# A change to a kernel

A Trainium2 kernel in raw Bass for eight cores. Each change is traced through the code before it is run; then its result is given, and at the end why.

## The inputs

The reference program's inputs, by name, type and shape, before any split over the cores:

~~~text
x: float32 [32, 100, 512]
ctx_4096: float32 [32, 1444, 512]
L0_attn_attn_qkvw: float32 [512, 1536]
L0_attn_attn_qkvb: float32 [1536]
L0_attn_attn_ow: float32 [512, 512]
L0_attn_attn_ob: float32 [512]
L0_xattn_wq: float32 [512, 512]
L0_xattn_wk: float32 [128, 512]
L0_xattn_wv: float32 [128, 512]
L0_xattn_wo: float32 [512, 512]
L0_xattn_ln_w: float32 [512]
L0_ffn_gate_wq: int32 [1792, 512]
L0_ffn_gate_scale: float32 [1792]
L0_ffn_up_wq: int32 [1792, 512]
L0_ffn_up_scale: float32 [1792]
L0_ffn_down_wq: int32 [512, 1792]
L0_ffn_down_scale: float32 [512]
~~~

## The kernel

This version passes the check below. Parts that the changes do not touch are left out, as marked.

~~~python
from contextlib import ExitStack
import concourse.bass as bass
from concourse import mybir
F32 = mybir.dt.float32
F32R = mybir.dt.float32r
I32 = mybir.dt.int32
ALU = mybir.AluOpType
ACT = mybir.ActivationFunctionType
AX = mybir.AxisListType
CORES, ALL_BATCHES = 8, 32
BATCH, SEQ, HID = ALL_BATCHES // CORES, 100, 512
TOK = BATCH * SEQ
CTX = 1444
HEADS, HD = 32, 16
KV = 8
REP = HEADS // KV
FFN = 1792
EARLY = 12
P = 128
CH = HID // P
EPS = 1e-5
SCALE = 0.25
VW = HD + 1
UN = [484, 480, 480]
UNITS = len(UN)
U0 = [sum(UN[:u]) for u in range(UNITS)]
UT = 4
KTN = [UN[k // UT] // UT for k in range(UNITS * UT)]
KT = len(KTN)
K0 = [sum(KTN[:k]) for k in range(KT)]
KTW, UW = max(KTN), max(UN)
TERMS = 3
STACK = TERMS * HD
PAIRS = 2
# ... lines 35 to 50 stand in the diff
        nc.tensor.matmul(out, ah, bh, start=first and n == 0, stop=False)
        nc.tensor.matmul(out, ah, bl, start=False, stop=False)
        last = nc.tensor.matmul(out, al, bh, start=False, stop=end and n == len(lhs) - 1)
    return last
# ... lines 55 to 87 stand in the diff
        done = nc.tensor.matmul(out[0:UNITS * REST, 0:UR], rest_queries[:, at:at + UNITS * REST], keys[:, R0[unit]:R0[unit] + UR],
                                start=unit == 0, stop=unit == UNITS - 1)
    return done
# ... lines 91 to 99 left out
    def bank(self, name):
        return self.uses[name] % self.banks
# ... lines 102 to 108 left out
def encode_schedule():
# ... lines 110 to 209 left out
    maxima(TAIL[4])
    steps += [("ctx_turned", BATCH * UNITS - 1), ("normed_turned", b)]
# ... lines 212 to 218 stand in the diff
    CTX_UNITS = BATCH * UNITS
    HALF_HEADS = HEADS // 2
    QUADS = HALF_HEADS // 4
    QUAD = (0, 2, 1, 3)
# ... lines 223 to 225 left out
    with ExitStack() as ctx:
        def sb(name, shape, dt):
            return ctx.enter_context(nc.sbuf_tensor("e_" + name, shape, dt))
        def sem(name):
            return ctx.enter_context(nc.semaphore("e_" + name))
# ... lines 231 to 234 left out
        ident = sb("ident", [P, P], F32)
        zeros = sb("zeros", [1, P], F32)
# ... lines 237 to 245 left out
        otok = sb("otok", [SEQ, HID], F32)
        hn = otok
# ... lines 248 to 254 stand in the diff
        stats = sb("stats", [SEQ, 6], F32)
        mv = sb("mv", [SEQ, 2], F32)
# ... lines 257 to 268 left out
        ps_s = ctx.enter_context(nc.psum_tensor("e_ps_s", [P, 4, 512], F32))
        ps_x = ctx.enter_context(nc.psum_tensor("e_ps_x", [P, 2, 512], F32))
# ... lines 271 to 302 left out
        x_read = [sem(f"x_read{i}") for i in range(2)]
        rsum_done = sem("rsum_done")
        oT_high = sem("oT_high")
# ... lines 306 to 318 left out
        kst0_ready = sem("kst0_ready")
        qst0_ready = sem("qst0_ready")
# ... lines 321 to 327 stand in the diff
        pieces = [wqkv[:, :, HID:2 * HID], wqkv[:, :, 0:HID], wqkv[:, :, 2 * HID:3 * HID], wout, wqT]
        before = [None, None, ("keys", CH - 1), ("queries", CH - 1), ("values", BATCH - 1)]
        first_use = {("keys", 0): 0, ("queries", 0): 1, ("values", 0): 2, ("project", 0): 3, ("early_queries", 0): 4}
# ... lines 331 to 338 left out
        def in_bank(head):
            chunk, rest = divmod(head, 8)
# ... lines 341 to 343 left out
        def highs(n):
# ... lines 345 to 353 left out
        def _(sp):
# ... lines 355 to 370 left out
            for h in range(2):
                rows = slice(2 * h, 2 * h + 2)
# ... lines 373 to 390 left out
            for step, *at in schedule:
# ... lines 392 to 410 left out
                elif step == "early_keys":
# ... lines 412 to 414 left out
                    load_key_stacks(nc.sync, kst0, kparts[0], 0, kst0_in)
                elif step == "early_queries" and at[0] == CH - 1:
                    for m in range(CH):
                        wait_read(sp, ("early_queries", m))
                    for part, q in enumerate((q0_h, q0_l)):
# ... lines 420 to 431 stand in the diff
            for i in range(2):
                sp.wait_ge(x1_sent[i], 16 * (BATCH // 2))
                sp.wait_ge(kp_sent[i], 2 * 16 * (CTX_UNITS // 2))
        @block.tensor
        def _(pe):
            def use(step):
                i = ring.bank(step)
                if ring.before(step) > 0:
                    pe.wait_ge(x_read[i], ring.before(step))
                return ps_x[:, i, :], x_full[i]
# ... lines 442 to 445 left out
            def features(step, slot, tokens=slice(0, TOK), chunks=range(CH)):
                out, full = use(step)
# ... lines 448 to 452 left out
            def hidden(step, left, slot):
                out, full = use(step)
                triple(nc, out[0:SEQ, :], left, [(w_h[:, slot, c, :], w_l[:, slot, c, :]) for c in range(CH)]).then_inc(full, 1)
            def turn_rows(step, src):
                out, full = use(step)
                for c in range(CH):
                    done = nc.tensor.transpose(out[:, c * SEQ:(c + 1) * SEQ], src[:, c * P:(c + 1) * P], ident[0:SEQ, 0:SEQ])
                done.then_inc(full, 1)
            def scores(b, n):
# ... lines 462 to 467 left out
                for two in range(2):
                    for m in range(2):
                        for r in range(2 * two, 2 * two + 2):
                            rows = slice(32 * r, 32 * r + 32)
                            done = nc.tensor.matmul(ps_s[0:SEQ, r, m * 2 * SEQ:(m + 1) * 2 * SEQ], qT[rows, 2 * n + m, batch(b)],
                                                    kdiag[rows, 2 * n + m, :, batch(b)], start=True, stop=True)
                    done.then_inc(s_full, 1)
            def turn(step):
# ... lines 476 to 478 left out
                out, full = use(step)
                for c in range(4):
                    done = nc.tensor.transpose(out[0:SEQ, c * SEQ:(c + 1) * SEQ], prob[:, n, in_bank(4 * QUAD[j] + c), :], ident[0:SEQ, 0:SEQ])
                done.then_inc(full, 1)
            def weigh(b, n, j):
# ... lines 484 to 487 left out
                for c in range(4):
                    done = nc.tensor.matmul(ps_o[32 * c:32 * c + VW, j, :], vself[:, b, HALF_HEADS * n + 4 * QUAD[j] + c, :],
# ... lines 490 to 515 left out
            def turn_values(step):
# ... lines 517 to 519 left out
                out, full = use(step)
                for t in range(UT):
                    done = nc.tensor.transpose(out[0:w, t * P:(t + 1) * P], vT[:, t * w:(t + 1) * w], ident[:, :])
# ... lines 523 to 526 left out
            for s in schedule:
# ... lines 528 to 560 left out
                elif step == "max":
                    if at[0] == 0:
                        pe.wait_ge(kst0_in, 16 * KST_DMAS)
                        pe.wait_ge(qst0_in, 16 * QST_DMAS)
                    _, pair, tile, unit = maximum(at[0])
# ... lines 566 to 574 stand in the diff
                    ctx_keys(*at)
                elif step == "ctx_values":
# ... lines 577 to 580 left out
        def _(act):
            def weights(piece, *half):
                slot = piece % 2
# ... lines 584 to 595 left out
            for s in schedule:
# ... lines 597 to 599 left out
                elif step == "inputs":
                    rows = slice(2 * at[0], 2 * at[0] + 2)
# ... lines 602 to 666 left out
        def _(dve):
# ... lines 668 to 705 left out
            for s in schedule:
# ... lines 707 to 771 left out
                elif step == "normed_turned":
                    dve.wait_ge(hT_high, at[0] + 1)
                    nc.vector.tensor_tensor(xT_l[:, :, batch(at[0])], tokens4(ps_x[:, ring.bank(s), :]),
                                            xT_h[:, :, batch(at[0])].bitcast(F32), ALU.subtract).then_inc(x_read[ring.bank(s)], 1)
                elif step == "early_queries":
                    m = at[0]
                    dve.wait_ge(q0_high, m + 1)
                    nc.vector.scalar_tensor_tensor(q0_l[:, m, :], ps_x[:, ring.bank(s), 0:SEQ], SCALE, q0_h[:, m, :].bitcast(F32),
                                                   ALU.mult, ALU.subtract).then_inc(x_read[ring.bank(s)], 1)
                elif step == "max":
                    n = at[0]
                    _, pair, tile, unit = maximum(n)
# ... lines 784 to 809 stand in the diff
            identity(nc, pool, ident[:, :], zeroed).then_inc(const_done, 1)
            nc.gpsimd.memset(vself[:, :, :, HD:VW], 1.0).then_inc(const_done, 1)
            nc.gpsimd.memset(vaug[:, :, :, :, HD:VW], 1.0).then_inc(const_done, 1)
# ... lines 813 to 815 left out
            for step, *at in schedule:
                if step == "split":
                    n = at[0]
                    u, c = divmod(n, CH)
# ... lines 820 to 831 left out
                elif step == "ctx_read":
                    u = at[0]
                    w = UN[u % UNITS]
# ... lines 835 to 837 left out
                    nc.gpsimd.tensor_tensor(kp_l[:, u % 2, 0:w], kp_l[:, u % 2, 0:w], kp_h[:, u % 2, 0:w].bitcast(F32),
                                            ALU.subtract).then_inc(kp_low, 1)
                elif step == "early_keys":
                    pool.wait_ge(w_split, 2 * len(pieces) + 1)
                    nc.gpsimd.memset(kst0[:, :, :].bitcast(F32), 1.0).then_inc(kst0_ready, 1)
# ... lines 843 to 849 stand in the diff
                    nc.gpsimd.memset(kst1[:, :, :].bitcast(F32), 1.0).then_inc(kst1_ones, 1)
                elif step == "scores" and at[1] == 1:
# ... lines 852 to 854 left out
                    nc.gpsimd.tensor_tensor(xb[:, b % 2, :], xb[:, b % 2, :], bout_b[:, :], ALU.add).then_inc(xb_done, 1)
# ... lines 856 to 867 left out
class FeedMemory:
    STAGES = 4
    HOLD = 4
    def __init__(self, nc, ctx):
        def sb(name, shape, dt):
            return ctx.enter_context(nc.sbuf_tensor("f_" + name, shape, dt))
# ... lines 874 to 891 left out
def feed_forward(nc, y, down_h, raw, lows, x2, x2T_h, x2T_l, gate_h, up_h, low_flag, gate_in, gscale, up_in, uscale, down_in, dscale, y_out):
    def build(m, ctx, minus_half, eps):
        def sb(name, shape, dt):
            return ctx.enter_context(nc.sbuf_tensor("f_" + name, shape, dt))
        def sem(name):
            return ctx.enter_context(nc.semaphore("f_" + name))
        TILES = FFN // P
        PIECES = 3
        STAGES = m.STAGES
        HOLD = m.HOLD
# ... lines 902 to 905 left out
        UNITS = [(tile, 0, BATCH - 1) for tile in range(PRE)] + [(tile, BATCH - 1, BATCH) for tile in range(PRE)]
# ... lines 907 to 1188 left out
def attend(nc, vaug, kst0, kst1, qst0, qrest0, kst1_in, kst1_ones, first_mrow_in, xT_h, xT_l, wq_h, wq_l, qparts, kparts, x1_in, wo, gate_in, up_in, down_in, size_scratch, x2, x2T_h, x2T_l, gate_h, up_h, low_flag, feed):
    with ExitStack() as ctx:
        def sb(name, shape, dt):
            return ctx.enter_context(nc.sbuf_tensor("c_" + name, shape, dt))
        def sem(name):
            return ctx.enter_context(nc.semaphore("c_" + name))
        HH = GROUPS * REP
        SLOTS = 3
        STEPS = PARTS * KT
        LEAD = 5
        AHEAD = 8
        QB = 2
        TILES = FFN // P
        PIECES = [("wo", c, None) for c in range(CH)] + [(kind, tile, src) for tile in range(TILES) for kind, src in
# ... lines 1203 to 1213 left out
        MX = 3
        with ExitStack() as before:
# ... lines 1216 to 1231 stand in the diff
        oT_h = sb("oT_h", [P, CH, SEQ], F32R)
        oT_l = sb("oT_l", [P, CH, SEQ], F32R)
# ... lines 1234 to 1245 left out
        size_col = sb("size_col", [P, 1], F32)
        size_row = sb("size_row", [1, P], F32)
# ... lines 1248 to 1254 stand in the diff
        zeroed = sem("zeroed")
        const_done = sem("const_done")
        q_zeroed = [sem(f"q_zeroed{b}") for b in range(QB)]
        k_ones = [None, kst1_ones] + [sem(f"k_ones{i}") for i in range(2, SLOTS)]
        kst_in = [sem("kst_in0"), kst1_in] + [sem(f"kst_in{i}") for i in range(2, SLOTS)]
        f_full = sem("f_full")
        q_high = sem("q_high")
        q_sent = sem("q_sent")
        qst_in = [sem(f"qst_in{b}") for b in range(QB)]
        mx_full = sem("mx_full")
# ... lines 1265 to 1271 stand in the diff
        mrow_in = sem("mrow_in")
        st_full = [sem(f"st_full{i}") for i in range(PAIRS)]
# ... lines 1274 to 1278 left out
        oT_full = sem("oT_full")
        oT_high = sem("oT_high")
        proj_full = sem("proj_full")
# ... lines 1282 to 1287 left out
        x2T_full = sem("x2T_full")
        x2T_high = sem("x2T_high")
# ... lines 1290 to 1299 left out
        def taken_by(s):
            if s < KT - LEAD:
                return MAXIMA + AHEAD + max(0, -(-(s + 1) * (MAXIMA - AHEAD) // (KT - LEAD)))
            return min(PARTS * MAXIMA, MAXIMA + -(-(s + 1 + LEAD) * MAXIMA // KT))
        def taken(s):
            return range(taken_by(s - 1), taken_by(s))
        def maxima_of(s):
            return next((h for h in range(1, PARTS) if taken_by(s - 2) < MAXIMA * (h + 1) <= taken_by(s - 1)), None)
# ... lines 1308 to 1314 stand in the diff
                parts[2] = [("out", h - 1)] + parts[2]
            if h % HALVES == 0 and h > 0 and k in AFTER:
                parts[2] = [(AFTER[k], h // HALVES - 1)] + parts[2]
            if s in (LOW_AT, FLAG_AT):
                parts[2] = parts[2] + [("low" if s == LOW_AT else "flag", 0)]
            return parts
        AFTER = {2: "o_turned", 4: "proj", 6: "norm", 7: "x2_turned"}
        NO_BANK = ("norm", "low", "flag")
        last = [("out", PARTS - 1)] + [(kind, BATCH - 1) for kind in AFTER.values()]
        first = []
# ... lines 1325 to 1329 left out
        def bank_of(use):
            return LAST_BANK if use in last else place[use] % MX
        def loads(n, slots):
            return n // slots + (n % slots > 0)
        def load_piece(queue, i):
            kind, at, src = PIECES[i]
            if kind == "wo":
                queue.dma_start(stage[:, i % STAGES, :].bitcast(F32), wo[:, at, :]).then_inc(piece_in[i % STAGES], 16)
            else:
                queue.dma_start(stage[:, i % STAGES, :], src[at]).then_inc(piece_in[i % STAGES], 16)
        block = ctx.enter_context(nc.Block())
        @block.sync
        def _(sp):
            def load_keys(h):
                b, part = divmod(h, HALVES)
# ... lines 1345 to 1356 stand in the diff
                load_query_stacks(nc.sync, qst[b % QB], qrest[b % QB], qparts, b, qst_in[b % QB])
            def load_maxima(h):
# ... lines 1359 to 1365 stand in the diff
                sp.dma_start(x1[:, :], x1_in[b]).then_inc(x1_in_sb, 16)
            def load_pieces(pieces):
# ... lines 1368 to 1371 left out
            def send_queries(m):
                sp.wait_ge(mx_read, place["features", m] + 1)
                for part, q in enumerate((q_h, q_l)):
                    sp.dma_start(qparts[part, 1:, m].rearrange("b p t -> p b t"),
# ... lines 1376 to 1404 left out
        def _(pe):
            def to_bank(use):
# ... lines 1407 to 1409 left out
                elif i >= MX:
                    pe.wait_ge(mx_read, i - MX + 1)
                return bank_of(use)
            def take_maximum(n):
                h, pair, tile, unit = maximum(n)
                b, part = divmod(h, HALVES)
                if n % MAXIMA == 0:
                    if b > 0:
                        pe.wait_ge(qst_in[b % QB], 16 * QST_DMAS * loads(b, QB))
                    pe.wait_ge(kst_in[h % SLOTS], 16 * KST_DMAS * loads(h, SLOTS))
# ... lines 1420 to 1428 stand in the diff
                at = slice(m * P, (m + 1) * P)
# ... lines 1430 to 1438 stand in the diff
                h, k = divmod(s, KT)
                if k == 0 and pair == 0:
                    if h == 0:
                        pe.wait_ge(first_mrow_in, 16 * MROW_DMAS)
                    else:
                        pe.wait_ge(mrow_in, 16 * MROW_DMAS * h)
# ... lines 1445 to 1453 stand in the diff
                b, part = divmod(h, HALVES)
                if k == 0 and h > 0:
                    pe.wait_ge(pv_read, h)
                for pair in range(PAIRS):
                    pe.wait_ge(exp_done[pair], s + 1)
                for c in range(GROUPS):
                    done = nc.tensor.matmul(ps_pv[32 * c:32 * c + VW, 0:REP * SEQ], vaug[0:KTN[k], b, k, GROUPS * part + c, :],
                                            prob[0:KTN[k], s % 2, c, :], start=k == 0, stop=k == KT - 1)
                done.then_inc(pv_done, 1)
            def turn_outputs(h):
                pe.wait_ge(pv_read, h + 1)
                bank = to_bank(("out", h))
                for i in range(REP):
                    done = nc.tensor.transpose(ps_mx[0:SEQ, bank, i * P:(i + 1) * P], oT[:, i * SEQ:(i + 1) * SEQ], ident[:, :])
                done.then_inc(o_full, 1)
            def turn_rows(step, src, full):
                bank = to_bank(step)
                for c in range(CH):
                    done = nc.tensor.transpose(ps_mx[:, bank, c * SEQ:(c + 1) * SEQ], src[:, c * P:(c + 1) * P], ident[0:SEQ, 0:SEQ])
# ... lines 1473 to 1476 left out
            def project(b):
# ... lines 1478 to 1481 left out
                triple(nc, ps_mx[0:SEQ, bank, :], [(oT_h[:, c, :], oT_l[:, c, :]) for c in range(CH)],
                       [(wo_h[:, c, :], wo_l[:, c, :]) for c in range(CH)]).then_inc(proj_full, 1)
            def turn_normed(b):
                pe.wait_ge(x2_done, b + 1)
                turn_rows(("x2_turned", b), x2[:, b, :], x2T_full)
            def nothing(at):
                pass
# ... lines 1489 to 1495 stand in the diff
                parts = step_work(s) if s < STEPS else [[]] * 4
                if s < STEPS:
                    scores(s, 0)
                for kind, at in parts[0] + parts[1]:
                    fill[kind](at)
                if s < STEPS:
                    scores(s, 1)
                for kind, at in parts[2]:
# ... lines 1504 to 1511 left out
            def x2_split():
                pe.wait_ge(mx_read, place["x2_turned", BATCH - 1] + 1)
# ... lines 1514 to 1518 left out
        def _(act):
            def read_output(h):
                act.wait_ge(pv_done, KT * (h + 1))
# ... lines 1522 to 1527 stand in the diff
                    act.wait_ge(st_full[pair], s + 1)
                    if s >= 2:
                        act.wait_ge(pv_done, s - 1)
                    nc.scalar.activation(prob[0:KTN[k], s % 2, 2 * pair:2 * pair + 2, :], ps_st[0:KTN[k], pair, :, 0:REP * SEQ],
# ... lines 1532 to 1537 stand in the diff
                        act.wait_ge(piece_kept, kept(i))
                        load_piece(nc.scalar, i + STAGES)
# ... lines 1540 to 1548 left out
        def _(dve):
            def take_maximum(n):
                h, pair, tile, unit = maximum(n)
                bank = bank_of(("max", n))
                dve.wait_ge(mx_full, n - MAXIMA + 1)
# ... lines 1554 to 1560 stand in the diff
                if n % MAXIMA == MAXIMA - 1:
# ... lines 1562 to 1569 stand in the diff
                nc.vector.tensor_scalar(q_h[:, m, SEQ:TOK], scores, SCALE, None, ALU.mult).then_inc(q_high, 1)
                dve.wait_ge(q_high, m + 1)
                nc.vector.scalar_tensor_tensor(q_l[:, m, SEQ:TOK], scores, SCALE, q_h[:, m, SEQ:TOK].bitcast(F32),
# ... lines 1573 to 1591 stand in the diff
                if h > 0:
                    dve.wait_ge(mx_read, place["out", h - 1] + 1)
                nc.vector.reciprocal(rsum[:, :].rearrange("p (i c) -> p i c", i=REP), o[:, :, :, HD]).then_inc(rsum_done, 1)
                dve.wait_ge(rsum_done, h + 1)
                b, part = divmod(h, HALVES)
                if b > 0:
                    dve.wait_ge(oT_full, b)
                nc.vector.tensor_tensor(otok[:, part].rearrange("p (c i d) -> p i c d", c=GROUPS, i=REP), o[:, :, :, 0:HD],
                                        rsum[:, :].rearrange("p (i c) -> p i c", i=REP).unsqueeze(3).to_broadcast([SEQ, REP, GROUPS, HD]),
                                        ALU.mult).then_inc(mx_read, 1)
# ... lines 1602 to 1609 stand in the diff
                if b > 0:
                    dve.wait_ge(proj_full, b)
                split_turned(("o_turned", b), oT_full, oT_high, oT_h[:, :, :], oT_l[:, :, :])
            def split_normed(b):
                tokens = slice(b * SEQ, (b + 1) * SEQ)
                if b == 0:
                    dve.wait_ge(q_sent, 2 * 16 * CH)
                split_turned(("x2_turned", b), x2T_full, x2T_high, x2T_h[:, :, tokens], x2T_l[:, :, tokens])
            def residual(b):
                dve.wait_ge(proj_full, b + 1)
# ... lines 1620 to 1648 left out
        def _(pool):
            identity(nc, pool, ident[:, :], zeroed).then_inc(const_done, 1)
            nc.gpsimd.memset(minus_half[:, :], -0.5).then_inc(const_done, 1)
# ... lines 1652 to 1662 stand in the diff
                if kind != "wo":
                    if at == 0:
                        pool.wait_ge(f_full, CH)
                    high = gate_h if kind == "gate" else up_h
                    nc.gpsimd.tensor_copy(high[:, at, :], stage[:, i % STAGES, :]).then_inc(piece_kept, 1)
# ... lines 1668 to 1671 left out
                nc.gpsimd.tensor_tensor(wo_l[:, at, :], piece, wo_h[:, at, :].bitcast(F32), ALU.subtract).then_inc(piece_kept, 1)
# ... lines 1673 to 1690 left out
def program(nc, x, xT, ctxT, wqkv, bqk, bv, wout, bout, wqT, lnw, wkvT, head_mask, wo, gate, gscale, up, uscale, down, dscale, y):
    def scratch(name, shape, dt):
        return nc.dram_tensor(name, shape, dt, kind="Internal").ap()
    x1 = scratch("x1_scratch", (BATCH, SEQ, HID), F32)
    qparts = scratch("qparts_scratch", (2, BATCH, CH, P, SEQ), F32)
    kparts = scratch("kparts_scratch", (BATCH, 2, P, CTX), F32)
    low = scratch("low_scratch", (P, 1), F32)
    with ExitStack() as ctx:
        def sb(name, shape, dt):
            return ctx.enter_context(nc.sbuf_tensor(name, shape, dt))
# ... lines 1701 to 1703 left out
        vaug = sb("vaug", [KTW, BATCH, KT, KV, VW], F32)
        with ExitStack() as before:
            def early(name, shape):
                return before.enter_context(nc.sbuf_tensor(name, shape, F32))
            y_sb = early("y_sb", [SEQ, BATCH, HID])
            down_h = before.enter_context(nc.sbuf_tensor("f_down_h", [P, FFN // P, HID], F32R))
        with ExitStack() as before:
            stage = early("e_stage", [P, 3, 2 * HID])
            xT_f = early("e_xT_f", [P, CH, TOK])
            bv_b = early("e_bv_b", [SEQ, HID])
            bqk_b = early("e_bqk_b", [P, 2 * CH])
# ... lines 1715 to 1728 stand in the diff
        with ExitStack() as before:
            xT_h = before.enter_context(nc.sbuf_tensor("e_xT_h", [P, CH, TOK], F32R))
            xT_l = before.enter_context(nc.sbuf_tensor("e_xT_l", [P, CH, TOK], F32R))
            w_h = before.enter_context(nc.sbuf_tensor("e_w_h", [P, 2, CH, HID], F32R))
            w_l = before.enter_context(nc.sbuf_tensor("e_w_l", [P, 2, CH, HID], F32R))
            xb = early("e_xb", [SEQ, 2, HID])
        gate_h = sb("gate_h", [P, EARLY, HID], F32R)
        up_h = sb("up_h", [P, EARLY, HID], F32R)
# ... lines 1737 to 1743 stand in the diff
        x2T_l = sb("x2T_l", [P, CH, TOK], F32R)
        low_flag = sb("low_flag", [1, 1], I32)
        attend(nc, vaug, kst0, kst1, qst0, qrest0, kst1_in, kst1_ones, mrow_in, xT_h, xT_l, w_h[:, 0], w_l[:, 0], qparts, kparts, x1, wo,
               gate, up, down, low, x2, x2T_h, x2T_l, gate_h, up_h, low_flag,
               feed_forward(nc, y_sb, down_h, raw, lows, x2, x2T_h, x2T_l, gate_h, up_h, low_flag, gate, gscale, up, uscale, down, dscale, y))
# ... lines 1749 to 1783 left out
        for core in range(CORES):
# ... lines 1785 to 1790 left out
~~~

## The check

Each version is built for the chip and then run in the instruction-level simulator with its race detector on. The run must end, and the outputs must be finite and agree with the reference within bounds. A version can fail by a data race, a semaphore race, a deadlock, NaN or inf, wrong values, a read of memory that it has not written, or a refusal by the build. The simulator fills memory that was never written with NaN and refuses most reads of bytes that still belong to an earlier tile.

## Change 1, to the kernel above

~~~diff
--- before.py
+++ after.py
@@ -35,16 +35,18 @@
 HALVES = KV // (2 * PAIRS)
 GROUPS = 2 * PAIRS
 PARTS = BATCH * HALVES
-COLS = 2 * REP * SEQ
-FULL, REST = divmod(COLS, P)
-PER_PAIR = FULL * UNITS + 1
-MAXIMA = PAIRS * PER_PAIR
+ROW = 64
+COLS = REP * SEQ
+GROUP_FULL, GROUP_REST = divmod(COLS, P)
+FULL, REST = 2 * GROUP_FULL, 2 * GROUP_REST
+PER_PAIR = FULL * UNITS
+MAXIMA = PAIRS * (PER_PAIR + 1)
 UR = CTX // UNITS + 1
 R0 = [0, UR, CTX - UR]
 REST_COLS = (2 * UNITS - 1) * REST
-MROW_DMAS = 2 * (PAIRS + 1)
+MROW_DMAS = 2 * 2 * 2
 KST_DMAS = 2 * TERMS
-QST_DMAS = 2 * TERMS + TERMS
+QST_DMAS = 2 * 2 * TERMS
 def triple(nc, out, lhs, rhs, first=True, end=True):
     last = None
     for n, ((ah, al), (bh, bl)) in enumerate(zip(lhs, rhs)):
@@ -55,33 +57,43 @@
 def load_key_stacks(queue, keys, kparts, part, loaded):
     for group in range(2):
         for r, kind in enumerate((0, 0, 1)):
-            at = STACK * group + HD * r
+            at = ROW * group + HD * r
             src = kparts[kind].rearrange("(h a g d) k -> h g d a k", h=HALVES, a=PAIRS, g=2)
             queue.dma_start(keys[at:at + HD].bitcast(F32), src[part, group]).then_inc(loaded, 16)
 def load_query_stacks(queue, queries, rest_queries, qparts, b, loaded):
     for group in range(2):
         for r, kind in enumerate((0, 1, 0)):
-            at = STACK * group + HD * r
+            at = ROW * group + HD * r
             src = qparts[kind, b].rearrange("a (g d i) t -> g d a (i t)", g=2, i=REP)[group]
-            cols = slice(group * REP * SEQ, (group + 1) * REP * SEQ)
-            queue.dma_start(queries[at:at + HD, :, cols].bitcast(F32), src).then_inc(loaded, 16)
-            if group == 1:
-                rest = rest_queries[at:at + HD, :, (UNITS - 1) * REST:UNITS * REST].bitcast(F32)
-                queue.dma_start(rest, src[:, :, REP * SEQ - REST:REP * SEQ]).then_inc(loaded, 16)
-def load_maxima_rows(queue, queries, part, high, low, loaded):
-    for r, (rows, rest) in enumerate((high, low)):
-        to = queries[2 * STACK + r:2 * STACK + r + 1, part * PAIRS:(part + 1) * PAIRS, :].bitcast(F32)
+            queue.dma_start(queries[at:at + HD, :, :].bitcast(F32), src).then_inc(loaded, 16)
+            first = (UNITS - 1) * REST + group * GROUP_REST
+            rest = rest_queries[at:at + HD, :, first:first + GROUP_REST].bitcast(F32)
+            queue.dma_start(rest, src[:, :, GROUP_FULL * P:COLS]).then_inc(loaded, 16)
+def load_maxima_rows(queue, queries, part, rows, rest, loaded):
+    for group in range(2):
+        at = ROW * group + STACK
+        to = queries[at:at + 2, part * PAIRS:(part + 1) * PAIRS, :].bitcast(F32)
         for a in range(PAIRS):
-            queue.dma_start(to[:, a, 0:FULL * P], rows[a * FULL:(a + 1) * FULL, :].bitcast(F32)).then_inc(loaded, 16)
-        queue.dma_start(to[:, :, FULL * P:COLS], rest[:, :].bitcast(F32)).then_inc(loaded, 16)
+            first = (group * PAIRS + a) * 2 * GROUP_FULL
+            queue.dma_start(to[:, a, 0:GROUP_FULL * P], rows[first:first + 2 * GROUP_FULL, :].bitcast(F32)).then_inc(loaded, 16)
+            queue.dma_start(to[:, a, GROUP_FULL * P:COLS], rest[a:a + 1, :, group * GROUP_REST:(group + 1) * GROUP_REST].bitcast(F32)
+                            ).then_inc(loaded, 16)
+def column(pair, tile):
+    group, tile = divmod(tile, GROUP_FULL)
+    return (group * PAIRS + pair) * GROUP_FULL + tile
 def maximum(n):
-    h, rest = divmod(n, MAXIMA)
-    pair, rest = divmod(rest, PER_PAIR)
-    tile, unit = divmod(rest, UNITS)
-    return h, pair, tile, unit
+    h, i = divmod(n, MAXIMA)
+    if i >= PAIRS * PER_PAIR:
+        return h, i - PAIRS * PER_PAIR, FULL, 0
+    pair, i = divmod(i, PER_PAIR)
+    i, group = divmod(i, 2)
+    tile, unit = divmod(i, UNITS)
+    return h, pair, group * GROUP_FULL + tile, unit
 def scores_to_reduce(nc, out, queries, rest_queries, keys, tile, unit):
     if tile < FULL:
-        return nc.tensor.matmul(out[:, 0:UN[unit]], queries[:, tile * P:(tile + 1) * P], keys[:, U0[unit]:U0[unit] + UN[unit]],
+        group, tile = divmod(tile, GROUP_FULL)
+        rows = slice(ROW * group, ROW * group + STACK)
+        return nc.tensor.matmul(out[:, 0:UN[unit]], queries[rows, tile * P:(tile + 1) * P], keys[rows, U0[unit]:U0[unit] + UN[unit]],
                                 start=True, stop=True)
     for unit in range(UNITS):
         at = (UNITS - 1 - unit) * REST
@@ -212,7 +224,7 @@
     assert reduced == MAXIMA
     return steps
 def encode(nc, x, xT, ctxT, wqkv, bqk, bv, wout, bout, wqT, lnw, wkvT, head_mask, stage, xT_f, bv_b, bqk_b, mask, prob, xT_h, xT_l, w_h, w_l, xb,
-           vaug, kst0, kst1, qst0, qrest0, mrow_h, mrow_l, mrest_h, mrest_l, kst1_in, kst1_ones, mrow_in, x1_out, qparts, kparts):
+           vaug, kst0, kst1, qst0, qrest0, mrow, mrest, kst1_in, kst1_ones, mrow_in, x1_out, qparts, kparts):
     schedule = encode_schedule()
     ring = Ring([s for s in schedule if s[0] in ("keys", "queries", "values", "turn", "tokens", "tokens_turned", "project",
                                                 "normed_turned", "ctx_turned", "early_queries", "max", "turn_maxima")], 2)
@@ -248,7 +260,8 @@
         oT_h = sb("oT_h", [P, CH, SEQ], F32R)
         oT_l = sb("oT_l", [P, CH, SEQ], F32R)
         q0_h, q0_l = oT_h, oT_l
-        pmax = sb("pmax", [P, PAIRS, FULL, UNITS], F32)
+        pmax = sb("pmax", [P, PAIRS * FULL, UNITS], F32)
+        nsplit = sb("nsplit", [P, 2 * PAIRS, 2, GROUP_FULL], F32R)
         prest = sb("prest", [UNITS * REST, PAIRS], F32)
         nmax = sb("nmax", [P, PAIRS * FULL], F32)
         nrest = sb("nrest", [PAIRS, REST], F32)
@@ -321,7 +334,8 @@
         kst0_in = sem("kst0_in")
         qst0_in = sem("qst0_in")
         nmax_done = sem("nmax_done")
-        mhi_done = sem("mhi_done")
+        nhigh_done = sem("nhigh_done")
+        nsplit_done = sem("nsplit_done")
         nrest_done = sem("nrest_done")
         mrest_high = sem("mrest_high")
         mrest_done = sem("mrest_done")
@@ -420,12 +434,12 @@
                         sp.dma_start(qparts[part, 0].rearrange("c p t -> p c t"), q[:, :, :].bitcast(F32)).then_inc(q0_sent, 16)
                 elif step == "load_queries":
                     sp.wait_ge(q0_sent, 2 * 16)
-                    sp.wait_ge(qst0_ready, 2)
+                    sp.wait_ge(qst0_ready, 1)
                     load_query_stacks(nc.sync, qst0, qrest0, qparts, 0, qst0_in)
                 elif step == "turn_maxima":
                     wait_read(sp, ("turn_maxima", 0))
                     sp.wait_ge(mrest_done, 1)
-                    load_maxima_rows(nc.sync, qst0, 0, (mrow_h, mrest_h), (mrow_l, mrest_l), mrow_in)
+                    load_maxima_rows(nc.sync, qst0, 0, mrow, mrest, mrow_in)
                 elif step == "second_keys":
                     sp.wait_ge(kst1_ones, 1)
                     load_key_stacks(nc.sync, kst1, kparts[0], 1, kst1_in)
@@ -566,9 +580,9 @@
                     out, full = use(s)
                     scores_to_reduce(nc, out, qst0[:, pair, :], qrest0[:, pair, :], kst0[:, pair, :], tile, unit).then_inc(full, 1)
                 elif step == "turn_maxima":
-                    pe.wait_ge(nmax_done, 1)
+                    pe.wait_ge(nsplit_done, 1)
                     out, full = use(s)
-                    nc.tensor.transpose(out[0:PAIRS * FULL, 0:P], nmax[:, :], ident[:, :])
+                    nc.tensor.transpose(out[0:2 * PAIRS * FULL, 0:P], nsplit[:, :, :, :].rearrange("p g r t -> p (g r t)").bitcast(F32), ident[:, :])
                     nc.tensor.transpose(out[0:PAIRS, P:P + UNITS * REST], prest[:, :], ident[0:UNITS * REST, 0:UNITS * REST]
                                         ).then_inc(full, 1)
                 elif step == "ctx":
@@ -784,26 +798,29 @@
                     scores = ps_x[:, ring.bank(s), :]
                     wait_full(dve, s)
                     if tile < FULL:
-                        nc.vector.reduce_max(pmax[:, pair, tile, unit:unit + 1], scores[:, 0:UN[unit]], AX.X).then_inc(x_read[ring.bank(s)], 1)
+                        nc.vector.reduce_max(pmax[:, column(pair, tile), unit:unit + 1], scores[:, 0:UN[unit]], AX.X).then_inc(x_read[ring.bank(s)], 1)
                     else:
                         nc.vector.reduce_max(prest[:, pair:pair + 1], scores[0:UNITS * REST, 0:UR], AX.X).then_inc(x_read[ring.bank(s)], 1)
                     if n == MAXIMA - 1:
                         wait_read(dve, ("max", n - 1))
                         wait_read(dve, ("max", n))
-                        nc.vector.tensor_reduce(nmax[:, :].rearrange("p (a t) -> p a t", a=PAIRS), pmax[:, :, :, :], AX.X, ALU.max,
+                        nc.vector.tensor_reduce(nmax[:, :], pmax[:, :, :], AX.X, ALU.max,
                                                 negate=True).then_inc(nmax_done, 1)
+                        dve.wait_ge(nmax_done, 1)
+                        nc.vector.tensor_copy(nsplit[:, :, 0, :], nmax[:, :].rearrange("p (g t) -> p g t", t=GROUP_FULL)).then_inc(nhigh_done, 1)
+                        dve.wait_ge(nhigh_done, 1)
+                        nc.vector.tensor_tensor(nsplit[:, :, 1, :], nmax[:, :].rearrange("p (g t) -> p g t", t=GROUP_FULL),
+                                                nsplit[:, :, 0, :].bitcast(F32), ALU.subtract).then_inc(nsplit_done, 1)
                 elif step == "turn_maxima":
-                    turned = ps_x[0:PAIRS * FULL, ring.bank(s), 0:P]
+                    turned = ps_x[0:2 * PAIRS * FULL, ring.bank(s), 0:P]
                     rest = ps_x[0:PAIRS, ring.bank(s), P:P + UNITS * REST].rearrange("p (u c) -> p c u", u=UNITS)
                     wait_full(dve, s)
-                    nc.vector.tensor_copy(mrow_h[:, :], turned).then_inc(mhi_done, 1)
                     nc.vector.tensor_reduce(nrest[:, :], rest, AX.X, ALU.max, negate=True).then_inc(nrest_done, 1)
-                    dve.wait_ge(mhi_done, 1)
                     dve.wait_ge(nrest_done, 1)
-                    nc.vector.tensor_tensor(mrow_l[:, :], turned, mrow_h[:, :].bitcast(F32), ALU.subtract).then_inc(x_read[ring.bank(s)], 1)
-                    nc.vector.tensor_copy(mrest_h[:, :], nrest[:, :]).then_inc(mrest_high, 1)
+                    nc.vector.tensor_copy(mrow[:, :], turned).then_inc(x_read[ring.bank(s)], 1)
+                    nc.vector.tensor_copy(mrest[:, 0, :], nrest[:, :]).then_inc(mrest_high, 1)
                     dve.wait_ge(mrest_high, 1)
-                    nc.vector.tensor_tensor(mrest_l[:, :], nrest[:, :], mrest_h[:, :].bitcast(F32), ALU.subtract).then_inc(mrest_done, 1)
+                    nc.vector.tensor_tensor(mrest[:, 1, :], nrest[:, :], mrest[:, 0, :].bitcast(F32), ALU.subtract).then_inc(mrest_done, 1)
         @block.gpsimd
         def _(pool):
             nc.gpsimd.memset(zeros[:, :], 0.0).then_inc(const_done, 1)
@@ -843,7 +860,6 @@
                     pool.wait_ge(in_split, 2)
                     wait_read(pool, ("queries", CH - 1))
                     wait_read(pool, ("values", BATCH - 1))
-                    nc.gpsimd.memset(qst0[:, :, :].bitcast(F32), 0.0).then_inc(qst0_ready, 1)
                     nc.gpsimd.memset(qrest0[:, :, :].bitcast(F32), 0.0).then_inc(qst0_ready, 1)
                 elif step == "second_keys":
                     wait_full(pool, ("turn", BATCH - 1, 1, QUADS - 1))
@@ -1216,16 +1232,16 @@
             memory = FeedMemory(nc, before)
         kst = [kst0, kst1] + [sb(f"kst{i}", [P, PAIRS, CTX], F32R) for i in range(2, SLOTS)]
         qst = [qst0] + [sb(f"qst{b}", [P, KV // 2, COLS], F32R) for b in range(1, QB)]
+        sb("spare1", [P, KV // 2 * COLS], F32)
         qrest = [qrest0] + [sb(f"qrest{b}", [P, KV // 2, REST_COLS], F32R) for b in range(1, QB)]
         prob = sb("prob", [KTW, 2, GROUPS, REP * SEQ], F32)
-        pmax = sb("pmax", [P, 2, PAIRS, FULL, UNITS], F32)
+        pmax = sb("pmax", [P, 2, PAIRS * FULL, UNITS], F32)
         prest = sb("prest", [UNITS * REST, 2, PAIRS], F32)
         nmax = sb("nmax", [P, PAIRS * FULL], F32)
         nrest = sb("nrest", [PAIRS, REST], F32)
-        mrow_h = sb("mrow_h", [PAIRS * FULL, P], F32R)
-        mrow_l = sb("mrow_l", [PAIRS * FULL, P], F32R)
-        mrest_h = sb("mrest_h", [PAIRS, REST], F32R)
-        mrest_l = sb("mrest_l", [PAIRS, REST], F32R)
+        nsplit = sb("nsplit", [P, 2 * PAIRS, 2, GROUP_FULL], F32R)
+        mrow = sb("mrow", [2 * PAIRS * FULL, P], F32R)
+        mrest = sb("mrest", [PAIRS, 2, REST], F32R)
         oT = sb("oT", [P, REP * SEQ], F32)
         rsum = sb("rsum", [SEQ, HH], F32)
         otok = sb("otok", [SEQ, HALVES, HID // HALVES], F32)
@@ -1248,7 +1264,8 @@
         size_most = sb("size_most", [1, 1], F32)
         ident = sb("ident", [P, P], F32)
         q_h, q_l = x2T_h, x2T_l
-        zeros = qrest0[0:1, :, :].rearrange("p a n -> p (a n)")
+        zeros = qrest0[0:1, :, :].rearrange("p a n -> p (a n)")[:, UNITS * REST:UNITS * REST + P]
+        finite = qrest0[0:1, :, :].rearrange("p a n -> p (a n)")[:, 0:COLS]
         ps_st = ctx.enter_context(nc.psum_tensor("c_ps_st", [P, PAIRS, 2, 512], F32))
         ps_mx = ctx.enter_context(nc.psum_tensor("c_ps_mx", [P, MX, 512], F32))
         ps_pv = ctx.enter_context(nc.psum_tensor("c_ps_pv", [P, 512], F32))
@@ -1265,7 +1282,8 @@
         mx_read = sem("mx_read")
         nmax_done = sem("nmax_done")
         m_full = sem("m_full")
-        mhi_done = sem("mhi_done")
+        nhigh_done = sem("nhigh_done")
+        nsplit_done = sem("nsplit_done")
         nrest_done = sem("nrest_done")
         mrest_high = sem("mrest_high")
         mrest_done = sem("mrest_done")
@@ -1308,7 +1326,7 @@
         def step_work(s):
             h, k = divmod(s, KT)
             now = [("max", n) for n in taken(s)]
-            parts = [now[0:1], now[1:2], now[2:3], now[3:]]
+            parts = [now[0:2], [], now[2:], []]
             if maxima_of(s):
                 parts[1] = parts[1] + [("turn", maxima_of(s))]
             if k == 1 and h > 0:
@@ -1345,12 +1363,14 @@
                 if h >= SLOTS:
                     for i in range(PAIRS):
                         sp.wait_ge(st_full[i], KT * (h - SLOTS + 1))
+                elif h > 1:
+                    sp.wait_ge(k_ones[h], 1)
                 load_key_stacks(nc.sync, kst[h % SLOTS], kparts[b], part, kst_in[h % SLOTS])
             def load_queries(b):
                 if b == 1:
                     sp.wait_ge(q_sent, 2 * 16 * CH)
                 if b < QB:
-                    sp.wait_ge(q_zeroed[b], 2)
+                    sp.wait_ge(q_zeroed[b], 1)
                 else:
                     for i in range(PAIRS):
                         sp.wait_ge(st_full[i], KT * HALVES * (b - QB + 1))
@@ -1359,7 +1379,7 @@
                 b, part = divmod(h, HALVES)
                 sp.wait_ge(mx_read, place["turn", h] + 1)
                 sp.wait_ge(mrest_done, h)
-                load_maxima_rows(nc.sync, qst[b % QB], part, (mrow_h, mrest_h), (mrow_l, mrest_l), mrow_in)
+                load_maxima_rows(nc.sync, qst[b % QB], part, mrow, mrest, mrow_in)
             def load_x1(b):
                 if b > 0:
                     sp.wait_ge(mx_read, place["proj", b - 1] + 1)
@@ -1420,9 +1440,8 @@
                 bank = to_bank(("max", n))
                 if n % MAXIMA == 0 and h < SLOTS:
                     pe.wait_ge(k_ones[h], 1)
-                rows = slice(0, P if b < QB else 2 * STACK)
                 at = part * PAIRS + pair
-                scores_to_reduce(nc, ps_mx[:, bank, :], qst[b % QB][rows, at, :], qrest[b % QB][rows, at, :], kst[h % SLOTS][rows, pair, :],
+                scores_to_reduce(nc, ps_mx[:, bank, :], qst[b % QB][:, at, :], qrest[b % QB][:, at, :], kst[h % SLOTS][:, pair, :],
                                  tile, unit).then_inc(mx_full, 1)
             def features(m):
                 bank = to_bank(("features", m))
@@ -1430,9 +1449,10 @@
                 triple(nc, ps_mx[:, bank, 0:TOK - SEQ], [(wq_h[:, c, at], wq_l[:, c, at]) for c in range(CH)],
                        [(xT_h[:, c, SEQ:TOK], xT_l[:, c, SEQ:TOK]) for c in range(CH)]).then_inc(f_full, 1)
             def turn_maxima(h):
-                pe.wait_ge(nmax_done, h)
+                pe.wait_ge(nsplit_done, h)
                 bank = to_bank(("turn", h))
-                nc.tensor.transpose(ps_mx[0:PAIRS * FULL, bank, 0:P], nmax[:, :], ident[:, :])
+                nc.tensor.transpose(ps_mx[0:2 * PAIRS * FULL, bank, 0:P], nsplit[:, :, :, :].rearrange("p g r t -> p (g r t)").bitcast(F32),
+                                    ident[:, :])
                 nc.tensor.transpose(ps_mx[0:PAIRS, bank, P:P + UNITS * REST], prest[:, h % 2, :],
                                     ident[0:UNITS * REST, 0:UNITS * REST]).then_inc(m_full, 1)
             def scores(s, pair):
@@ -1445,9 +1465,9 @@
                 if s > 0:
                     pe.wait_ge(exp_done[pair], s)
                 for group in range(2):
-                    done = nc.tensor.matmul(ps_st[0:KTN[k], pair, group, 0:REP * SEQ], kst[h % SLOTS][:, pair, K0[k]:K0[k] + KTN[k]],
-                                            qst[h // HALVES % QB][:, h % HALVES * PAIRS + pair, group * REP * SEQ:(group + 1) * REP * SEQ],
-                                            start=True, stop=True)
+                    rows = slice(ROW * group, ROW * group + STACK + 2)
+                    done = nc.tensor.matmul(ps_st[0:KTN[k], pair, group, 0:COLS], kst[h % SLOTS][rows, pair, K0[k]:K0[k] + KTN[k]],
+                                            qst[h // HALVES % QB][rows, h % HALVES * PAIRS + pair, :], start=True, stop=True)
                 done.then_inc(st_full[pair], 1)
             def values(s):
                 h, k = divmod(s, KT)
@@ -1489,7 +1509,7 @@
             fill = {"features": features, "max": take_maximum, "turn": turn_maxima, "out": turn_outputs, "o_turned": turn_tokens, "proj": project,
                     "x2_turned": turn_normed, "norm": nothing, "low": nothing, "flag": nothing}
             pe.wait_ge(const_done, 3)
-            nc.tensor.matmul(ps_pv[:, 0:REP * SEQ], zeros[:, 0:P], zeros[:, 0:REP * SEQ], start=True, stop=True)
+            nc.tensor.matmul(ps_pv[:, 0:REP * SEQ], zeros, finite, start=True, stop=True)
             for kind, at in first:
                 fill[kind](at)
             for s in range(STEPS + 1):
@@ -1522,6 +1542,19 @@
                 if h > 0:
                     act.wait_ge(o_full, h)
                 nc.scalar.copy(oT[:, :], ps_pv[:, 0:REP * SEQ]).then_inc(pv_read, 1)
+            def turned_high(step, full, high_done, high):
+                kind, b = step
+                act.wait_ge(full, b + 1)
+                nc.scalar.copy(high, ps_mx[:, bank_of(step), 0:CH * SEQ].rearrange("p (c q) -> p c q", c=CH)).then_inc(high_done, 1)
+            def tokens_high(b):
+                if b > 0:
+                    act.wait_ge(proj_full, b)
+                turned_high(("o_turned", b), oT_full, oT_high, oT_h[:, :, :])
+            def normed_high(b):
+                if b == 0:
+                    act.wait_ge(q_sent, 2 * 16 * CH)
+                turned_high(("x2_turned", b), x2T_full, x2T_high, x2T_h[:, :, b * SEQ:(b + 1) * SEQ])
+            highs = {"o_turned": tokens_high, "x2_turned": normed_high}
             for s in range(STEPS):
                 h, k = divmod(s, KT)
                 for pair in range(PAIRS):
@@ -1532,6 +1565,9 @@
                                          ACT.Exp).then_inc(exp_done[pair], 1)
                 if k == 0 and h > 0:
                     read_output(h - 1)
+                for kind, at in step_work(s)[2]:
+                    if kind in ("o_turned", "x2_turned"):
+                        highs[kind](at)
                 for i in range(CH, len(PIECES)):
                     if square_at(i) + 1 == s and i + STAGES < len(PIECES):
                         act.wait_ge(squared, i - CH + 1)
@@ -1554,7 +1590,7 @@
                 if n % MAXIMA == 0 and h > 2:
                     dve.wait_ge(m_full, h - 2)
                 if tile < FULL:
-                    out, scores = pmax[:, h % 2, pair, tile, unit:unit + 1], ps_mx[:, bank, 0:UN[unit]]
+                    out, scores = pmax[:, h % 2, column(pair, tile), unit:unit + 1], ps_mx[:, bank, 0:UN[unit]]
                 else:
                     out, scores = prest[:, h % 2, pair:pair + 1], ps_mx[0:UNITS * REST, bank, 0:UR]
                 nc.vector.reduce_max(out, scores, AX.X).then_inc(mx_read, 1)
@@ -1562,8 +1598,12 @@
                     dve.wait_ge(mx_read, place["max", n] + 1)
                     if h > 1:
                         dve.wait_ge(m_full, h - 1)
-                    nc.vector.tensor_reduce(nmax[:, :].rearrange("p (a t) -> p a t", a=PAIRS), pmax[:, h % 2], AX.X, ALU.max,
-                                            negate=True).then_inc(nmax_done, 1)
+                    nc.vector.tensor_reduce(nmax[:, :], pmax[:, h % 2], AX.X, ALU.max, negate=True).then_inc(nmax_done, 1)
+                    dve.wait_ge(nmax_done, h)
+                    nc.vector.tensor_copy(nsplit[:, :, 0, :], nmax[:, :].rearrange("p (g t) -> p g t", t=GROUP_FULL)).then_inc(nhigh_done, 1)
+                    dve.wait_ge(nhigh_done, h)
+                    nc.vector.tensor_tensor(nsplit[:, :, 1, :], nmax[:, :].rearrange("p (g t) -> p g t", t=GROUP_FULL),
+                                            nsplit[:, :, 0, :].bitcast(F32), ALU.subtract).then_inc(nsplit_done, 1)
             def split_features(m):
                 scores = ps_mx[:, bank_of(("features", m)), 0:TOK - SEQ]
                 dve.wait_ge(f_full, m + 1)
@@ -1573,19 +1613,17 @@
                                                ALU.mult, ALU.subtract).then_inc(mx_read, 1)
             def split_maxima(h):
                 bank = bank_of(("turn", h))
-                turned = ps_mx[0:PAIRS * FULL, bank, 0:P]
+                turned = ps_mx[0:2 * PAIRS * FULL, bank, 0:P]
                 rest = ps_mx[0:PAIRS, bank, P:P + UNITS * REST].rearrange("p (u c) -> p c u", u=UNITS)
                 dve.wait_ge(m_full, h)
                 if h > 1:
                     dve.wait_ge(mrow_in, 16 * MROW_DMAS * (h - 1))
-                nc.vector.tensor_copy(mrow_h[:, :], turned).then_inc(mhi_done, 1)
                 nc.vector.tensor_reduce(nrest[:, :], rest, AX.X, ALU.max, negate=True).then_inc(nrest_done, 1)
-                dve.wait_ge(mhi_done, h)
                 dve.wait_ge(nrest_done, h)
-                nc.vector.tensor_tensor(mrow_l[:, :], turned, mrow_h[:, :].bitcast(F32), ALU.subtract).then_inc(mx_read, 1)
-                nc.vector.tensor_copy(mrest_h[:, :], nrest[:, :]).then_inc(mrest_high, 1)
+                nc.vector.tensor_copy(mrow[:, :], turned).then_inc(mx_read, 1)
+                nc.vector.tensor_copy(mrest[:, 0, :], nrest[:, :]).then_inc(mrest_high, 1)
                 dve.wait_ge(mrest_high, h)
-                nc.vector.tensor_tensor(mrest_l[:, :], nrest[:, :], mrest_h[:, :].bitcast(F32), ALU.subtract).then_inc(mrest_done, 1)
+                nc.vector.tensor_tensor(mrest[:, 1, :], nrest[:, :], mrest[:, 0, :].bitcast(F32), ALU.subtract).then_inc(mrest_done, 1)
             def outputs(h):
                 o = ps_mx[0:SEQ, bank_of(("out", h)), :].rearrange("p (i c v) -> p i c v", i=REP, c=GROUPS)
                 dve.wait_ge(o_full, h + 1)
@@ -1602,8 +1640,9 @@
             def split_turned(step, full, high_done, high, low):
                 kind, b = step
                 turned = ps_mx[:, bank_of(step), 0:CH * SEQ].rearrange("p (c q) -> p c q", c=CH)
-                dve.wait_ge(full, b + 1)
-                nc.vector.tensor_copy(high, turned).then_inc(high_done, 1)
+                if b == BATCH - 1:
+                    dve.wait_ge(full, b + 1)
+                    nc.vector.tensor_copy(high, turned).then_inc(high_done, 1)
                 dve.wait_ge(high_done, b + 1)
                 nc.vector.tensor_tensor(low, turned, high.bitcast(F32), ALU.subtract).then_inc(mx_read, 1)
             def split_tokens(b):
@@ -1652,11 +1691,10 @@
             nc.gpsimd.memset(eps[:, :], EPS).then_inc(const_done, 1)
             pool.wait_ge(const_done, 3)
             for slot in range(2, SLOTS):
-                nc.gpsimd.memset(kst[slot][2 * STACK:P].bitcast(F32), 1.0).then_inc(k_ones[slot], 1)
+                nc.gpsimd.memset(kst[slot][:, :, :].bitcast(F32), 1.0).then_inc(k_ones[slot], 1)
                 pool.wait_ge(k_ones[slot], 1)
             for b in range(1, QB):
                 nc.gpsimd.memset(qrest[b][:, :, :].bitcast(F32), 0.0).then_inc(q_zeroed[b], 1)
-                nc.gpsimd.memset(qst[b][:, :, :].bitcast(F32), 0.0).then_inc(q_zeroed[b], 1)
             def keep(i):
                 kind, at, _ = PIECES[i]
                 pool.wait_ge(piece_in[i % STAGES], 16 * (i // STAGES + 1))
@@ -1715,14 +1753,13 @@
             mask = early("e_mask", [P, 2])
         kst0 = sb("kst0", [P, PAIRS, CTX], F32R)
         qst0 = sb("qst0", [P, KV // 2, COLS], F32R)
+        sb("spare0", [P, KV // 2 * COLS], F32)
         qrest0 = sb("qrest0", [P, KV // 2, REST_COLS], F32R)
         with ExitStack() as before:
             prob = early("e_prob", [SEQ, 2, HEADS // 2, SEQ])
         kst1 = sb("kst1", [P, PAIRS, CTX], F32R)
-        mrow_h = sb("mrow0_h", [PAIRS * FULL, P], F32R)
-        mrow_l = sb("mrow0_l", [PAIRS * FULL, P], F32R)
-        mrest_h = sb("mrest0_h", [PAIRS, REST], F32R)
-        mrest_l = sb("mrest0_l", [PAIRS, REST], F32R)
+        mrow = sb("mrow0", [2 * PAIRS * FULL, P], F32R)
+        mrest = sb("mrest0", [PAIRS, 2, REST], F32R)
         kst1_in = ctx.enter_context(nc.semaphore("kst1_in"))
         kst1_ones = ctx.enter_context(nc.semaphore("kst1_ones"))
         mrow_in = ctx.enter_context(nc.semaphore("mrow0_in"))
@@ -1737,7 +1774,7 @@
         with ExitStack() as before:
             early("e_over", [P, 2 * CH * TOK + 4 * CH * HID + 2 * HID - 2 * EARLY * HID])
             encode(nc, x, xT, ctxT, wqkv, bqk, bv, wout, bout, wqT, lnw, wkvT, head_mask, stage, xT_f, bv_b, bqk_b, mask, prob, xT_h, xT_l,
-                   w_h, w_l, xb, vaug, kst0, kst1, qst0, qrest0, mrow_h, mrow_l, mrest_h, mrest_l, kst1_in, kst1_ones, mrow_in,
+                   w_h, w_l, xb, vaug, kst0, kst1, qst0, qrest0, mrow, mrest, kst1_in, kst1_ones, mrow_in,
                    x1, qparts, kparts)
         x2 = sb("x2", [SEQ, BATCH, HID], F32)
         x2T_h = sb("x2T_h", [P, CH, TOK], F32R)
~~~

### Trace

1. Hunks in order.
   - Constants: ROW 64, COLS 400, GROUP_FULL 3, GROUP_REST 16, new DMA counts.
   - Loaders, `column`, `maximum`, `scores_to_reduce`: rows 0-47 and 64-111, maxima in rows 48-49 and 112-113.
   - `encode`: arguments; `pmax` reshaped; `nsplit`; semaphores `nhigh_done` and `nsplit_done`; `qst0_ready` wait 2 to 1; the `qst0` memset goes; transpose of `nsplit`.
   - `attend`: `spare1`, `nsplit`, `mrow`, `mrest`, `zeros`/`finite`, step work, `k_ones` wait in `load_keys`, 50-row scores, ScalarE taking `o_turned`/`x2_turned` high parts, whole `kst` memset, `qst` memset gone.
   - `program`: `qst0` halved plus `spare0`; `mrow0` and `mrest0` replace four tensors between `kst1` and `xT_h`.

2. Counts. COLS = 400, divmod by 128 gives 3 and 16, so FULL = 6 and REST = 32. PER_PAIR = 18 and MAXIMA = 2·19 = 38, as before (2·(6·3+1)). Row loads: 2 groups × 2 pairs × 2 DMAs = 8 = MROW_DMAS. Query loads: 2 × 3 × 2 = 12 = QST_DMAS. The counts agree.

3. Enumeration. n = 0: pair 0, i = 0, group 0, tile 0, unit 0. n = 1: group 1, so tile 3, unit 0. n = 17: i = 8, group 1, tile 5, unit 2. n = 36 and 37 give tile FULL for pairs 0 and 1. `column(1, 5)` = (1·2+1)·3+2 = 11, the last of 12. All twelve columns get three units.

4. Maxima layout. `nsplit` column (g, r, t) turns into row g·6 + r·3 + t. `first = (group * PAIRS + a) * 2 * GROUP_FULL` takes six rows: three high, then three low. They fill two destination rows of 384. The rest takes high and low of 16 columns from `mrest[a]`. The values reach rows 48-49 and 112-113, facing ones in `kst`.

5. Unwritten rows. Does anything read `qst` rows 50-63 now that the memset is gone? Reduction uses `slice(ROW * group, ROW * group + STACK)`, 48 rows, and scores use 50. No printed reader touches them. `qrest` is read on all 128 rows but is still zeroed whole, and group 0 puts its 16 columns at 64-79, group 1 at 80-95, so the groups do not mix.

6. Row tiles. Rows 64-113 and 0-49 are different row tiles, which the Trainium skill's PSUM page warns must not write one bank at once. The two score groups write `ps_st[..., pair, group, ...]`, separate 2 KiB banks. Consecutive maxima mostly use different banks, and reuse passes `mx_read` or `x_read`. Separate banks, and those waits at reuse, settle it.

7. `zeros` is flat columns 96-223 of row 0: pair 0 columns 96-159 and pair 1 columns 0-63. Loaded columns are 64-95 only, so `zeros` stays zero, and `finite` holds zeros and real queries. The product is 0.

8. Semaphores. `qst0_ready` gets one increment from the `qrest0` memset, after Pool has waited for the old readers; the load waits for 1. `q_zeroed[1]` likewise gets 1. The whole `kst2` memset could overlap the key load, but `elif h > 1: sp.wait_ge(k_ones[h], 1)` orders it. `nsplit` rewriting at h waits `m_full` h−1, which follows the transpose that read it.

9. ScalarE high parts in `attend`. For b = 0..2 ScalarE copies after `full` b+1 and DVE waits `high_done` b+1; for b = 3 DVE copies itself. ScalarE has issued both exps of step s before waiting for the turn in part 2 of s, and PE reaches part 2 needing exps of s−1 only. `tokens_high` waits `proj_full`, `normed_high` waits `q_sent`. No cycle appears in the printed lines.

10. Overlays in `program`, in bytes per partition. The first early block is 12288 + 6400 + 2048 + 32 + 8 = 20776. Above it lie `kst0` 11552, `qst0` 6400, `spare0` 6400, `qrest0` 2560, a total of 26912. The block stays covered thanks to `spare0`; without it the total would be 20512.

11. The second overlay: `prob = early("e_prob", [SEQ, 2, HEADS // 2, SEQ])` is 2·16·100·4 = 12800 bytes. It is released, and `kst1` starts at the same place with 2·1444·4 = 11552. Formerly 512 + 512 + 128 + 128 followed, ending at 12832, past 12800. Now 512 + 256 follow, ending at 12320. The next tensor is `xT_h`, with only semaphores between. So does `e_prob` reach into `e_xT_h`? Yes, by 12800 − 12320 = 480 bytes on partitions 0-99.

12. What lies there. In `prob` it is n = 1, the last 120 values: the tail of head slot 14 and all of slot 15. In `xT_h` it is chunk 0, tokens 0-119: all of batch 0 and 20 tokens of batch 1. `w_h`, `w_l` and `xb` lie further on and are not hit.

13. Are both live together? The `normed_turned` step keeps normalized tokens in `xT_h[:, :, batch(at[0])]` (DVE subtracts against it after `hT_high`). Batch 0 feeds `early_queries`, and `attend` reads `xT_h[:, c, SEQ:TOK]` in `features`. `prob` is filled anew for each batch b and n up to `("turn", BATCH - 1, 1, QUADS - 1)`. Work on batch 0's maxima is interleaved with encoding of later batches by the schedule, so a `prob[:, 1]` fill for a later batch meets normalized `xT_h` data still needed.

14. Is there an order between them? PE issues `scores(b, 1)`, the fill follows `s_full`, and PE is free to run other steps until its turn of `prob`. A PE read of `xT_h` for `early_queries` in that gap has only its `normed_turned` inputs to wait for. The semaphores were built for disjoint buffers; no printed wait ties the fill of `prob` to `xT_h` readers. The exact schedule order, lines 110 to 209, is left out. Where engine queues happen to order the accesses, tokens 100-119 of batch 1 would instead be overwritten.

15. Weighing. Steps 2 to 10 close. The finding is the 480-byte overlap of `e_prob` with `e_xT_h`, certain from the addresses if allocation is stacked as the code's own sizes suppose. Its effect depends on hidden schedule lines: most likely an unordered pair of accesses reported by the race detector before outputs are compared, otherwise a read refused because its bytes belong to `e_prob`. The forecast is a data race, with some chance of a pass if the schedule keeps the two apart.

Verdict before the run: it fails with a data race (chance of passing: 27 in 100).

### Result

The version failed with a data race.

~~~text
RaceCondition: Single-core race (core 0)
READ(e_xT_h) without proper synchronization with prior op WRITE(e_prob) which is DVE instruction #86, but this READ is only synchronized with DVE instructions through #84.
Prior Instruction I-2137 : DVE TensorTensor wait:S[e_x_full1]>=18 out=[dt.float32@e_prob_set+2400:[[3200, 100], [1, 800]]] in=[dt.float32@e_ps_s_set+1024:[[2048, 100], [512, 2], [1, 400]], dt.float32@e_smax_set+24:[[32, 100], [1, 8], [0, 100]]] op=AluOpType.subtract  update:S[e_s_read]++1
Current Instruction I-1106 :  PE Matmult wait:S[e_x_read1]>=26 out=[dt.float32@e_ps_x_set+512:[[1024, 128], [1, 100]]] in=[dt.float32r@e_xT_h_set:[[1600, 128], [1, 100]], dt.float32r@e_w_h_set+384:[[4096, 128], [1, 128]]] start_tensor_calc=True stop_tensor_calc=False tile_size=(128, 128) tile_position=(0, 0) 
~~~

## Trying a fix

Steps 11 to 14 found it: DVE #86 writes `e_prob` elements 2400 to 3199 while PE's last early-queries chunk (`e_w_h` column 384) reads `e_xT_h` tokens 0-99. Disjoint addresses must return. `attend` has an analogous 416-byte shrink beside `FeedMemory`; it is refilled as a precaution.

~~~diff
--- before.py
+++ after.py
@@ -1243,4 +1243,5 @@
         mrow = sb("mrow", [2 * PAIRS * FULL, P], F32R)
         mrest = sb("mrest", [PAIRS, 2, REST], F32R)
+        sb("spare3", [P, 104], F32)
         oT = sb("oT", [P, REP * SEQ], F32)
         rsum = sb("rsum", [SEQ, HH], F32)
@@ -1761,4 +1762,5 @@
         mrow = sb("mrow0", [2 * PAIRS * FULL, P], F32R)
         mrest = sb("mrest0", [PAIRS, 2, REST], F32R)
+        sb("spare2", [P, P], F32)
         kst1_in = ctx.enter_context(nc.semaphore("kst1_in"))
         kst1_ones = ctx.enter_context(nc.semaphore("kst1_ones"))
~~~

With 512 bytes more, `e_xT_h` starts at 12832, past the 12800 bytes of `e_prob`, as before the change. The 416 bytes in `attend` offset 1280 shrinking to 864, so its later tensors regain their old addresses and its total is unchanged. `encode` ends 96 bytes higher than in the passing version because of `nsplit`; an overflow there is unlikely. A fault hidden behind this race, in the new ScalarE copies or the moved maxima, is the larger risk. Chance of passing: 77 in 100.

The patched version passed the check.

The run confirms that 512 more bytes before `xT_h` cure the fault, with no added wait; on a chip it was not run. The 416 bytes in `attend` were not tested alone, and whether its shrink put anything at risk beside `FeedMemory`, whose size is left out, is a guess. The patch gives up SBUF space the change had freed: 512 bytes per partition in `program` and 416 in `attend`.

## Why change 1 failed

The deciding rule comes from the code: its semaphores order accesses to each buffer, so two buffers that are live together must not share bytes. Before the change the four `mrow0` and `mrest0` tensors kept `e_xT_h` clear of `e_prob`: they ended at 12832, 32 bytes past the end of `e_prob`.

A chip could be harmed too: the bytes coincide, and the Trainium skill's architecture overview calls unsynchronized access to the same memory a real hazard. If the subtract lands after the normalized tokens are written and before they are read, the queries are wrong (not run).

The trace in hindsight. The forecast of a data race was right. Step 11 decided it, and step 12 placed the shared bytes on batch 0 of chunk 0, as the message shows. Step 14 is false in "has only its `normed_turned` inputs to wait for": `features` calls `use`, which waits on `x_read` for the bank. I-1106 waits for `e_x_read1` >= 26 and is still synchronized only through DVE #84, two instructions short of the write. Steps 13 and 14 rested on the left-out schedule for whether both buffers are live together. The result settles that doubt: the pair is unordered. The remark in step 14 on tokens 100-119 of batch 1 stays a guess. The patched version passed with the rest of the change in place.

To carry over. When tensors are shrunk or merged above a released buffer, add up in bytes whether those that follow still reach past the old buffer's end, and check which tensor now begins inside it while both are in use.
